# A change to a kernel

A Trainium2 kernel in raw Bass. Each change is traced through the code before it is run; then its result is given, and at the end why.

## The inputs

From the reference program:

~~~python
kernel_name = 'mk_seq_postln_d1_jaxref_r8_047b36'
_drawn_inputs = setup_inputs
def setup_inputs(seed: int=0):
    np.random.seed(seed)
    _w = jnp.asarray
    def _L0_attn_setup():
        import jax, jax.numpy as jnp
        import numpy as np
        B, T, C = (4, 256, 128)
        NH = 16
        HS = C // NH
        key = jax.random.key(seed)
        k1, k2, k3, k4, k5 = jax.random.split(key, 5)
        s_in = 1.0 / np.sqrt(C)
        x = jax.random.normal(k1, (B, T, C), dtype=jnp.float32)
        w_attn = jax.random.normal(k2, (C, 3 * C), dtype=jnp.float32) * s_in
        b_attn = jnp.zeros((3 * C,), dtype=jnp.float32)
        w_proj = jax.random.normal(k3, (C, C), dtype=jnp.float32) * s_in
        b_proj = jnp.zeros((C,), dtype=jnp.float32)
        return {'x': x, 'w_attn': w_attn, 'b_attn': b_attn, 'w_proj': w_proj, 'b_proj': b_proj}
    _L0_attn_in = _L0_attn_setup()
    def _L0_ffn_setup():
        import jax, jax.numpy as jnp
        import numpy as np
        DIM = 128
        def _reference_tuple_inner(x, W_r, W_k, W_v, mu_r, mu_k):
            B, T, C = x.shape
            x_prev = jnp.concatenate([jnp.zeros((B, 1, C), x.dtype), x[:, :-1, :]], axis=1)
            xr = mu_r * x + (1.0 - mu_r) * x_prev
            xk = mu_k * x + (1.0 - mu_k) * x_prev
            r = jax.nn.sigmoid(jnp.einsum('btc,dc->btd', xr, W_r))
            k = jnp.einsum('btc,dc->btd', xk, W_k)
            k_act = jnp.square(jax.nn.relu(k))
            out = r * jnp.einsum('btc,dc->btd', k_act, W_v)
            new_state = x[:, -1, :]
            return (out, new_state)
        key = jax.random.key(seed)
        ks = jax.random.split(key, 6)
        B, T, C = (8, 256, DIM)
        x = jax.random.normal(ks[0], (B, T, C), dtype=jnp.float32)
        s = 1.0 / np.sqrt(C)
        W_r = jax.random.uniform(ks[1], (C, C), jnp.float32, -s, s)
        W_k = jax.random.uniform(ks[2], (C, C), jnp.float32, -s, s)
        W_v = jax.random.uniform(ks[3], (C, C), jnp.float32, -s, s)
        mu_r = jax.random.uniform(ks[4], (C,), jnp.float32)
        mu_k = jax.random.uniform(ks[5], (C,), jnp.float32)
        return {'x': x, 'W_r': W_r, 'W_k': W_k, 'W_v': W_v, 'mu_r': mu_r, 'mu_k': mu_k}
    _L0_ffn_in = _L0_ffn_setup()
    _d = {'L0_attn_x': _L0_attn_in['x'], 'L0_attn_w_attn': _L0_attn_in['w_attn'], 'L0_attn_b_attn': _L0_attn_in['b_attn'], 'L0_attn_w_proj': _L0_attn_in['w_proj'], 'L0_attn_b_proj': _L0_attn_in['b_proj'], 'L0_ffn_W_r': _L0_ffn_in['W_r'], 'L0_ffn_W_k': _L0_ffn_in['W_k'], 'L0_ffn_W_v': _L0_ffn_in['W_v'], 'L0_ffn_mu_r': _L0_ffn_in['mu_r'], 'L0_ffn_mu_k': _L0_ffn_in['mu_k']}
    _x0 = _d['L0_attn_x']
    _d['L0_attn_x'] = jax.random.normal(jax.random.fold_in(jax.random.key(seed), 1), (8, 512, 128), dtype=_x0.dtype)
    del _x0
    return _d
def setup_inputs(seed=0):
    import zlib
    import numpy as np
    out = dict(_drawn_inputs(seed))
    spreads = {'L0_attn_b_attn': (0.0, 0.1), 'L0_attn_b_proj': (0.0, 0.1)}
    factors = {'L0_ffn_W_r': 3.02, 'L0_ffn_mu_r': 6.064}
    for name, (base, spread) in spreads.items():
        noise = np.random.default_rng([zlib.crc32(name.encode()), seed]).standard_normal(out[name].shape)
        drawn = base * np.exp(spread * noise) if base else spread * noise
        out[name] = jnp.asarray(drawn.astype(out[name].dtype))
    for name, factor in factors.items():
        out[name] = (out[name] * factor).astype(out[name].dtype)
    return out
~~~

## The kernel

This version passes the check below. Parts that the changes do not touch are left out, as marked.

~~~python
from contextlib import ExitStack
import concourse.bass as bass
from concourse import mybir
F32 = mybir.dt.float32
BF16 = mybir.dt.bfloat16
U32 = mybir.dt.uint32
ALU = mybir.AluOpType
ACT = mybir.ActivationFunctionType
AX_X = mybir.AxisListType.X
P = 128
NB, T, C = 8, 512, 128
NH = 16
HD = C // NH
NT = T // P
HG = 4
SLOTS = NH // HG
SCALE = float(HD) ** -0.5
EPS = 1e-5
LOWEST = -3.4e38
MASKED = -1e30
Q_PARTS = (0, 0, 0, 1, 1, 2)
K_PARTS = (0, 1, 2, 0, 1, 0)
MAX_ROW = len(Q_PARTS) * HD
PAIRS = SLOTS // 2
VW = 32
PCOL = (0, 512, 1024, 896)
# ... lines 27 to 29 left out
EX_FILLS = [[(2 * p + h, t) for h, t in fill] for p in range(HG // 2) for fill in EX_PAIR]
MX_FILLS = [[(2 * p + h, t) for h, t in fill] for p in range(HG // 2) for fill in MX_PAIR]
EX_UNITS, MX_UNITS = len(EX_FILLS), len(MX_FILLS)
# ... lines 33 to 52 stand in the diff
        n[SHARED_BANK[name]] += 1
        at[-1, name] = n[SHARED_BANK[name]]
    for b in range(NB):
        for name in SHARED_ORDER:
            prev_missing = b == 0 and name in ("Y1", "ynT", "proj", "x1T", "kT", "r", "kv")
# ... lines 58 to 63 left out
        at[NB, name] = n[SHARED_BANK[name]]
    return at
SHARED_USES = shared_uses()
LOOP_FROM, LOOP_TO = 2, 6
# ... lines 68 to 70 left out
    first = SHARED_USES[LOOP_FROM, name]
    per = SHARED_USES[LOOP_FROM + 1, name] - first
    return (b - LOOP_FROM) * per + first
def wait(eng, sem, value):
    if not isinstance(value, int) or value > 0:
        eng.wait_ge(sem, value)
# ... lines 77 to 80 left out
def block_kernel(nc, x, w_attn, b_attn, w_proj, b_proj, W_r, W_k, W_v, mu_r, mu_k, out):
    with ExitStack() as ctx:
        def sb(name, shape, dt=F32):
            return ctx.enter_context(nc.sbuf_tensor(name, shape, dt))
        def sem(name):
            return ctx.enter_context(nc.semaphore(name))
        ident = sb("ident", [P, P])
# ... lines 88 to 91 left out
        zero_b = sb("zero_b", [2 * NH, T], BF16)
# ... lines 93 to 95 left out
        w_o = sb("w_o", [P, C])
        w_ffn = sb("w_ffn", [P, 3, C])
        w_ffnT = sb("w_ffnT", [P, 3, C])
# ... lines 99 to 104 left out
        mu = [sb(f"mu{i}", [P, 1]) for i in range(2)]
        mu_rest = [sb(f"mu_rest{i}", [P, 1]) for i in range(2)]
        exponent = sb("exponent", [P, NT])
        x_in = [sb(f"x_in{i}", [P, NT, C]) for i in range(2)]
        x_res = [sb(f"x_res{i}", [P, NT, C]) for i in range(2)]
        xT = sb("xT", [P, T])
        q_part = sb("q_part", [P, 3, T], BF16)
        k_part = sb("k_part", [P, 3, T], BF16)
        q_rest = sb("q_rest", [P, T])
        k_rest = sb("k_rest", [P, T])
        q_st = [sb(f"q_st{i}", [P, NH, T], BF16) for i in range(2)]
        k_st = [sb(f"k_st{i}", [P, NH, T], BF16) for i in range(2)]
        vals = [sb(f"vals{i}", [P, NT, NH, VW]) for i in range(2)]
        yn = sb("yn", [P, NT, C])
        ynT = sb("ynT", [P, T])
        h1 = sb("h1", [P, NT, C])
        x1 = sb("x1", [P, NT, C])
        mix_cur = [sb(f"mix_cur{i}", [P, T]) for i in range(2)]
        mix_prev = [sb(f"mix_prev{i}", [P, T]) for i in range(2)]
        mixT = [sb(f"mixT{i}", [P, T]) for i in range(2)]
        gate = sb("gate", [P, NT, C])
        relu = sb("relu", [P, T])
        kact = sb("kact", [P, T])
        gated = sb("gated", [P, NT, C])
        h2 = sb("h2", [P, NT, C])
        o_sb = sb("o_sb", [P, NT, C])
        stats = [sb(f"stats{i}", [P, NT, 6]) for i in range(2)]
        mv = [sb(f"mv{i}", [P, NT, 2]) for i in range(2)]
        var_eps = [sb(f"var_eps{i}", [P, NT]) for i in range(2)]
        rstd = [sb(f"rstd{i}", [P, NT]) for i in range(2)]
# ... lines 135 to 140 left out
        rden = sb("rden", [P, NT, HG, 2])
        def bank_of(name):
            return ctx.enter_context(nc.psum_tensor(name, [P, T], F32))
        mx_ps = [bank_of(f"mx_ps{i}") for i in range(MX_BANKS)]
        ex_ps = [bank_of(f"ex_ps{i}") for i in range(EX_BANKS)]
        pv_ps = bank_of("pv_ps")
# ... lines 147 to 153 left out
        consts_v = sem("consts_v")
        ones_stacked = [sem(f"ones_stacked{i}") for i in range(2)]
        q_stacked, k_stacked = sem("q_stacked"), sem("k_stacked")
# ... lines 157 to 161 left out
        pv_done, yT_done, rden_done = sem("pv_done"), sem("yT_done"), sem("rden_done")
# ... lines 163 to 165 left out
        mid = [sem("q_mid"), sem("k_mid")]
        low = [sem("q_low"), sem("k_low")]
        xres_ready = sem("xres_ready")
        bn = [sem("bn1"), sem("bn2")]
        mean_var = [sem("mean_var1"), sem("mean_var2")]
        var_ready = [sem("var_ready1"), sem("var_ready2")]
        rstd_ready = [sem("rstd_ready1"), sem("rstd_ready2")]
        x1_done, o_done, h2_done = sem("x1_done"), sem("o_done"), sem("h2_done")
# ... lines 174 to 179 stand in the diff
        Q_DMAS = 16 * (len(Q_PARTS) + 1)
        K_DMAS = 16 * len(K_PARTS)
        def fixed(b):
            return isinstance(b, int)
        def has_prev(b):
            return not fixed(b) or b >= 1
        def has_next(b):
            return not fixed(b) or b <= NB - 2
        def exists(b, g):
            return not fixed(b) or 0 <= SLOTS * b + g < NB * SLOTS
        def over_sequences(eng, body):
# ... lines 191 to 195 left out
            for b in range(LOOP_TO, NB):
                body(b, b % 2)
        def wait_full(eng, name, b):
            i = SHARED_BANK[name]
            wait(eng, sh_full[i], shared_use(name, b))
# ... lines 201 to 219 stand in the diff
                sp.dma_start(q_st[par][MAX_ROW:MAX_ROW + 2, first::SLOTS, :],
                             m_rows[:, :]).then_inc(rows_stacked, 16)
            def store(b):
                wait(sp, o_done, b * NT + NT)
                sp.dma_start(out_d[b], o_sb[:, :, :]).then_inc(stored, 16)
# ... lines 225 to 230 left out
            for w, wd in enumerate((W_r, W_k, W_v)):
                sp.dma_start(w_ffn[:, w, :], wd).then_inc(w_loaded, 16)
            sp.dma_start(w_o[:, :], w_proj).then_inc(w_loaded, 16)
            sp.dma_start(b_v[:, :], b_attn[2 * C:3 * C].rearrange("(p a) -> p a", a=1)).then_inc(vecs_loaded, 16)
            sp.dma_start(b_o[:, :], b_proj.partition_broadcast(P)).then_inc(vecs_loaded, 16)
            for i, m in enumerate((mu_r, mu_k)):
# ... lines 237 to 250 stand in the diff
                    if g == 0:
                        if not fixed(b) or b >= 2:
                            wait_read(sp, "proj", b - 1)
                        sp.dma_start(x_res[par][:, :, :], x_d[b]).then_inc(xres_loaded[par], 16)
                    if exists(b, g + 1):
# ... lines 256 to 263 left out
                    elif g == 1 and has_next(b):
                        for which in range(2):
                            stack(which, 2, b + 1, 1 - par)
                    if g == 2 and (not fixed(b) or b >= 2):
                        store(b - 2)
                    if g == 3 and (not fixed(b) or b + 2 < NB):
                        wait_read(sp, "xT", b - 1)
# ... lines 271 to 278 stand in the diff
            def bank(name, b):
                i = SHARED_BANK[name]
                wait(pe, sh_read[i], shared_use(name, b) - 1)
                return sh_ps[i], sh_full[i]
            def transpose4(name, b, src):
                ps, full = bank(name, b)
                for t in range(NT):
                    last = pe.transpose(ps[:, t * P:(t + 1) * P], src(t), ident[:, :])
                last.then_inc(full, 1)
            def product4(name, b, lhs, rhs):
                ps, full = bank(name, b)
                for t in range(NT):
                    last = mm(ps[:, t * P:(t + 1) * P], lhs[:, t * P:(t + 1) * P], rhs, start=True, stop=True)
# ... lines 292 to 354 left out
            def attention_transposed(step_b):
                wait_read(pe, "Y1", step_b)
                transpose4("ynT", step_b, lambda t: yn[:, t, :])
            def project(step_b):
                wait_read(pe, "ynT", step_b)
                product4("proj", step_b, ynT, w_o[:, :])
            def x1_transposed(step_b, b):
                wait(pe, x1_done, b * NT + NT)
                transpose4("x1T", step_b, lambda t: x1[:, t, :])
            def ffn_in(step_b, b):
                wait(pe, mixed, b * 2 + 1)
                product("kT", step_b, w_ffnT[:, 1, :], mixT[1][:, :])
            def ffn_gate(step_b, b):
                wait(pe, mixed, b * 2 + 2)
                product4("r", step_b, mixT[0], w_ffnT[:, 0, :])
            def ffn_out(step_b, b):
                wait(pe, kact_done, b + 1)
                product4("kv", step_b, kact, w_ffnT[:, 2, :])
# ... lines 373 to 378 left out
            pe.wait_ge(w_loaded, 64)
            ps, full = bank("wT", -1)
# ... lines 381 to 387 stand in the diff
            pe.wait_ge(ones_stacked[0], 16)
            for u in range(MX_UNITS):
# ... lines 390 to 395 left out
            def body(b, par):
                for g in range(SLOTS):
                    for step in range(STEPS):
# ... lines 399 to 405 left out
                        if step in PV_AT and exists(b, g - 1):
                            if g:
# ... lines 408 to 452 stand in the diff
                ps, read = wait_full(act, name, b)
                act.activation(dst, ps[0:dst.shape[0], 0:cols], ACT.Copy).then_inc(read, 1)
            def exps(b, g, u):
                if u == 0:
                    wait(act, pv_done, b * SLOTS + (g - 1))
                wait(act, ex_full, b * (SLOTS * EX_UNITS) + (g * EX_UNITS + u + 1))
                src = ex_ps[u % EX_BANKS][:, :]
                (h, t), *more = EX_FILLS[u]
                if (h + 1, t) in more:
                    src = src.rearrange("p (h q) -> p h q", h=2)
                    dst = probs[g % 2][:, h:h + 2, PCOL[t]:PCOL[t] + T - t * P]
# ... lines 464 to 469 left out
            def sums(b, j):
                wait(act, pv_done, b * SLOTS + (2 * j + 2))
                if j == 1:
                    wait_full(act, "Y0", b)
                elif has_prev(b):
                    wait_full(act, "Y1", b)
                act.activation(yT[:, :], pv_ps[:, :], ACT.Copy).then_inc(yT_done, 1)
            q_and_k = (("q", q_part, q_rest, b_q), ("k", k_part, k_rest, b_k))
            def highs(i, step_b, b):
                name, part, _, bias = q_and_k[i]
                wait(act, (q_stacked, k_stacked)[i], b * (Q_DMAS, K_DMAS)[i])
                ps, _ = wait_full(act, name, step_b)
                act.activation(part[:, 0, :], ps[:, :], ACT.Identity, bias=bias[:, 0:1]).then_inc(high[i], 1)
            def mids(i, step_b, b):
                name, part, rest, _ = q_and_k[i]
                wait_read(act, name, step_b)
                act.activation(part[:, 1, :], rest[:, :], ACT.Copy).then_inc(mid[i], 1)
# ... lines 487 to 503 left out
            def rectify(step_b):
                ps, read = wait_full(act, "kT", step_b)
                act.activation(relu[:, :], ps[:, :], ACT.Relu).then_inc(read, 1)
            def gates(step_b):
                ps, read = wait_full(act, "r", step_b)
                act.activation(gate[:, :, :], ps[:, :].rearrange("p (t c) -> p t c", t=NT), ACT.Tanh, scale=0.5
                               ).then_inc(read, 1)
# ... lines 511 to 514 left out
            mids(0, -1, 0)
            mids(1, -1, 0)
            act.wait_ge(consts_g, 12)
            values(-1, 0, 0)
# ... lines 519 to 562 stand in the diff
                filled = b * (SLOTS * MX_UNITS) + (g * MX_UNITS + u + 1)
                (h, t), *more = MX_FILLS[u]
# ... lines 565 to 572 left out
                src = mx_ps[u % MX_BANKS][:, 0:n * heads].rearrange("p (h k) -> p h k", h=heads)
# ... lines 574 to 582 left out
            def rests(i, step_b, b):
                name, part, rest, bias = (("q", q_part, q_rest, b_q), ("k", k_part, k_rest, b_k))[i]
                wait(dve, high[i], b + 1)
                wait(dve, low[i], b)
                ps, read = wait_full(dve, name, step_b)
                dve.scalar_tensor_tensor(out=rest[:, :], in0=ps[:, :], scalar=bias[:, 0:1], in1=part[:, 0, :],
                                         op0=ALU.add, op1=ALU.subtract).then_inc(read, 1)
            def normalise(name, step_b, b, j):
# ... lines 591 to 593 left out
                dve.reciprocal(r, y[:, :, 2 * HD:2 * HD + 2]).then_inc(rden_done, 1)
                wait(dve, rden_done, b * PAIRS + (j + 1))
                if j == 0 and has_prev(b):
                    wait_full(dve, "ynT", step_b)
# ... lines 598 to 613 stand in the diff
                wait(dve, xres_ready, b + 1)
                wait(dve, x1_done, b * NT)
# ... lines 616 to 648 stand in the diff
                dve.tensor_scalar(mu_rest[i][:, :], mu[i][:, :], -1.0, 1.0, ALU.mult, ALU.add).then_inc(consts_v, 1)
            dve.wait_ge(b_qk_loaded, 32)
            rests(0, -1, 0)
            rests(1, -1, 0)
            dve.memset(q_st[1][:, :, :].bitcast(U32), 0).then_inc(consts_v, 1)
# ... lines 654 to 660 left out
            def body(b, par):
                for g in range(SLOTS):
                    for step in range(STEPS):
                        if exists(b, g + 2):
                            if g < 2:
# ... lines 666 to 690 stand in the diff
                        else:
# ... lines 692 to 705 stand in the diff
                wait_apart(pool, exp_done, b * (SLOTS * EX_UNITS) + (g * EX_UNITS + 5 * pair + 5), passed_g)
                for t in range(NT):
# ... lines 708 to 717 stand in the diff
                                   b_out[:, :].unsqueeze(1).to_broadcast([P, NT, C]), ALU.add).then_inc(xres_ready, 1)
            def deviations(i, b):
                wait(pool, mean_var[i], b * NT + NT)
                wait_apart(pool, (x1_done, o_done)[i], b * NT, passed_g)
# ... lines 722 to 734 stand in the diff
                    pool.memset(dst[:, :, s, 2 * HD + s:2 * HD + s + 1], 1.0).then_inc(consts_g, 1)
            def squares(step_b):
                wait_read(pool, "kT", step_b)
                pool.tensor_tensor(kact[:, :], relu[:, :], relu[:, :], ALU.mult).then_inc(kact_done, 1)
# ... lines 739 to 755 left out
            pool.affine_select(out=mask_wide[:, T - P:T], in_=mask_wide[:, T - P:T], compare_op=ALU.is_ge,
                               fill=MASKED, base=0, pattern=[[-1, P]], channel_multiplier=1).then_inc(mask_ready, 1)
# ... lines 758 to 764 stand in the diff
            ones_column(1)
            pool.memset(exponent[:, :], -0.5).then_inc(consts_g, 1)
            for i in range(2):
# ... lines 768 to 795 stand in the diff
    import numpy as _np
# ... lines 797 to 810 left out
~~~

## The check

Each version is built for the chip and then run in the instruction-level simulator with its race detector on. The run must end, and the outputs must be finite and agree with the reference within bounds. A version can fail by a data race, a semaphore race, a deadlock, NaN or inf, wrong values, a read of memory that it has not written, or a refusal by the build. The simulator fills memory that was never written with NaN and refuses most reads of bytes that still belong to an earlier tile.

## Change 1, to the kernel above

~~~diff
--- before.py
+++ after.py
@@ -33,20 +33,25 @@
 STEPS = MX_UNITS
 EX_AT = {p * len(MX_PAIR) + i: p * len(EX_PAIR) + i for p in range(HG // 2) for i in range(len(EX_PAIR))}
 PV_AT = {2: 0, 4: 1, 6: 2, 8: 3}
+PE_AT = {"maxT0": 2, "maxT1": 15, "maxT2": 26, "maxT3": 39, "xT": 3, "q": 7, "k": 9, "v": 22, "Y0": 35,
+         "Y1": 12, "ynT": 16, "proj": 20, "x1T": 30, "kT": 38, "r": 41, "kv": 44}
+ACT_AT = {"maxT0": 3, "maxT1": 16, "maxT2": 27, "maxT3": 40, "xT": 5, "q": 8, "k": 12, "q_mid": 13, "k_mid": 15,
+          "v": 23, "sums0": 33, "sums1": 10, "ynT": 18, "share0": 31, "share1": 32, "share2": 34, "share3": 36,
+          "kT": 39, "r": 42}
+DVE_AT = {"Y0": 37, "Y1": 14, "q": 10, "k": 13, "add1": 21, "stats1": 22, "stats1b": 23, "aggregates1": 24,
+          "norm1": 27, "norm1b": 28, "gated": 45, "add2": 45, "stats2": 46, "stats2b": 47, "aggregates2": 0,
+          "norm2": 3, "norm2b": 4}
+POOL_AT = {"deviations2": 0, "residual": 0, "q_low": 3, "k_low": 3, "deviations1": 6, "mix1": 7, "mix0": 9,
+           "squares": 9}
 MX_BANKS = 3
 EX_BANKS = 2
 def head_of(g, h):
     return h * SLOTS + g
-SHARED_ORDER = (
-    "maxT0 xT q k Y1 "
-    "ynT maxT1 proj "
-    "x1T maxT2 v Y0 kT "
-    "r maxT3 kv"
-).split()
+SHARED_ORDER = sorted(PE_AT, key=PE_AT.get)
 HEAD_ORDER = "xT q k v wT bp maxT3".split()
-TAIL_ORDER = "Y1 ynT proj x1T kT r kv".split()
-SHARED_BANK = dict.fromkeys("maxT0 q Y1 maxT1 x1T Y0 r kv wT".split(), 0) | \
-    dict.fromkeys("xT k ynT proj maxT2 v kT maxT3 bp".split(), 1)
+TAIL_ORDER = ["Y1"]
+SHARED_BANK = dict.fromkeys("maxT0 q Y1 maxT1 proj maxT2 Y0 maxT3 kv wT".split(), 0) | \
+    dict.fromkeys("xT k ynT v x1T kT r bp".split(), 1)
 def shared_uses():
     n, at = [0, 0], {}
     for name in HEAD_ORDER:
@@ -174,6 +179,12 @@
         key_shares, mixed = sem("key_shares"), sem("mixed")
         kact_done = sem("kact_done")
         stored = sem("stored")
+        yn_half, ynT_half, proj_half = sem("yn_half"), sem("ynT_half"), sem("proj_half")
+        ynT_copied, h1_half, x1T_half = sem("ynT_copied"), sem("h1_half"), sem("x1T_half")
+        prev_half, mixed_half, kT_half = sem("prev_half"), sem("mixed_half"), sem("kT_half")
+        relu_half = sem("relu_half")
+        kact_half, r_half, gate_half = sem("kact_half"), sem("r_half"), sem("gate_half")
+        kv_half, gated_half, h2_half = sem("kv_half"), sem("gated_half"), sem("h2_half")
         passed_v, passed_g, passed_s = sem("passed_v"), sem("passed_g"), sem("passed_s")
         x_d = x.rearrange("b (t p) c -> b p t c", p=P)
         out_d = out.rearrange("b (t p) c -> b p t c", p=P)
@@ -201,19 +212,25 @@
             return sh_ps[i], sh_read[i]
         def wait_read(eng, name, b):
             wait(eng, sh_read[SHARED_BANK[name]], shared_use(name, b))
+        ynT_ps, proj_ps, x1T_ps = mx_ps
+        kT_ps, kv_ps = ex_ps
+        r_ps = pv_ps
+        HALF = T // 2
+        half_tiles = lambda half: range(half * NT // 2, (half + 1) * NT // 2)
+        half_cols = lambda half: slice(half * HALF, (half + 1) * HALF)
         block = ctx.enter_context(nc.Block())
         @block.sync
         def _(sp):
             def stack(which, part, b, par):
                 if part == 0:
                     wait_apart(sp, exp_done, (b - 1) * (SLOTS * EX_UNITS), passed_s)
+                if which == 0 and part == 0:
+                    sp.dma_start(q_st[par][MAX_ROW:MAX_ROW + 2, :, :], zero_b[:, :]).then_inc(q_stacked, 16)
                 st, part_of, sem_of = ((q_st[par], q_part, q_stacked), (k_st[par], k_part, k_stacked))[which]
                 wait(sp, (high, mid, low)[part][which], b + 1)
                 for band, band_part in enumerate((Q_PARTS, K_PARTS)[which]):
                     if band_part == part:
                         sp.dma_start(st[band * HD:(band + 1) * HD, :, :], part_of[:, part, :]).then_inc(sem_of, 16)
-                if which == 0 and part == 0:
-                    sp.dma_start(st[MAX_ROW:MAX_ROW + 2, :, :], zero_b[:, :]).then_inc(q_stacked, 16)
             def stack_maxima(b, par, g, step_b, name):
                 wait_read(sp, name, step_b)
                 first = head_of(g, 0)
@@ -237,14 +254,14 @@
                 sp.dma_start(mu[i][:, :], m.rearrange("(p a) -> p a", a=1)).then_inc(vecs_loaded, 16)
             sp.wait_ge(consts_g, 5)
             sp.dma_start(k_st[0][MAX_ROW:MAX_ROW + 2, :, :], neg_one[:, :]).then_inc(ones_stacked[0], 16)
-            sp.wait_ge(consts_v, 1)
+            sp.wait_ge(consts_v, 4)
             for part in range(3):
                 for which in range(2):
                     stack(which, part, 0, 0)
             sp.dma_start(x_in[1][:, :, :], x_d[1]).then_inc(xin_loaded[1], 16)
             sp.wait_ge(consts_g, 13)
             sp.dma_start(k_st[1][MAX_ROW:MAX_ROW + 2, :, :], neg_one[:, :]).then_inc(ones_stacked[1], 16)
-            sp.wait_ge(consts_v, 7)
+            sp.wait_ge(consts_v, 8)
             stack_maxima(0, 0, 0, -1, "maxT3")
             def body(b, par):
                 for g in range(SLOTS):
@@ -271,8 +288,12 @@
                         sp.dma_start(x_in[par][:, :, :], x_d[b + 2]).then_inc(xin_loaded[par], 16)
             over_sequences(sp, body)
             store(NB - 2)
-            store(NB - 1)
-            sp.wait_ge(stored, 16 * NB)
+            for half in range(2):
+                tiles = half_tiles(half)
+                sp.wait_ge(o_done, (NB - 1) * NT + tiles.stop)
+                sp.dma_start(out_d[NB - 1][:, tiles.start:tiles.stop, :], o_sb[:, tiles.start:tiles.stop, :]
+                             ).then_inc(stored, 16)
+            sp.wait_ge(stored, 16 * (NB + 1))
         @block.tensor
         def _(pe):
             mm = pe.matmul
@@ -381,7 +402,7 @@
             for w in range(3):
                 last = pe.transpose(ps[:, w * P:(w + 1) * P], w_ffn[:, w, :], ident[:, :])
             last.then_inc(full, 1)
-            pe.wait_ge(consts_v, 4)
+            pe.wait_ge(consts_v, 5)
             ps, full = bank("bp", -1)
             mm(ps[:, 0:C], b_v_wide[:, :], w_o[:, :], start=True, stop=True).then_inc(full, 1)
             pe.wait_ge(consts_g, 9)
@@ -408,45 +429,69 @@
                                 weighted_values(b, par, g - 1, PV_AT[step])
                             else:
                                 weighted_values(b - 1, 1 - par, SLOTS - 1, PV_AT[step])
-                        if step == 3 and exists(b, g + 1):
+                        at = g * STEPS + step
+                        if at == PE_AT[f"maxT{g}"] and exists(b, g + 1):
                             max_transposed(f"maxT{g}", b, b, g + 1)
-                        if (g, step) == (2, 10):
+                        if at == PE_AT["Y0"]:
                             back_to_rows("Y0", b, b, 0)
                         if has_next(b):
-                            if (g, step) == (0, 4):
+                            if at == PE_AT["xT"]:
                                 x_transposed(b, b + 1, 1 - par)
-                            elif (g, step) == (0, 6):
+                            if at == PE_AT["q"]:
                                 queries(b)
-                            elif (g, step) == (0, 8):
+                            if at == PE_AT["k"]:
                                 keys(b)
-                            elif (g, step) == (2, 7):
+                            if at == PE_AT["v"]:
                                 values(b)
                         if has_prev(b):
-                            if (g, step) == (0, 10):
+                            if at == PE_AT["Y1"]:
                                 back_to_rows("Y1", b, b - 1, 1)
-                            elif (g, step) == (1, 1):
+                            if at == PE_AT["ynT"]:
                                 attention_transposed(b)
-                            elif (g, step) == (1, 4):
+                            if at == PE_AT["proj"]:
                                 project(b)
-                            elif (g, step) == (2, 2):
+                            if at == PE_AT["x1T"]:
                                 x1_transposed(b, b - 1)
-                            elif (g, step) == (2, 11):
+                            if at == PE_AT["kT"]:
                                 ffn_in(b, b - 1)
-                            elif (g, step) == (3, 1):
+                            if at == PE_AT["r"]:
                                 ffn_gate(b, b - 1)
-                            elif (g, step) == (3, 5):
+                            if at == PE_AT["kv"]:
                                 ffn_out(b, b - 1)
             over_sequences(pe, body)
             last_b = NB - 1
             for t in range(NT):
                 weighted_values(last_b, last_b % 2, SLOTS - 1, t)
             back_to_rows("Y1", NB, last_b, 1)
-            attention_transposed(NB)
-            project(NB)
-            x1_transposed(NB, last_b)
-            ffn_in(NB, last_b)
-            ffn_gate(NB, last_b)
-            ffn_out(NB, last_b)
+            for half in range(2):
+                pe.wait_ge(yn_half, half + 1)
+                for t in half_tiles(half):
+                    last = pe.transpose(ynT_ps[:, t * P:(t + 1) * P], yn[:, t, :], ident[:, :])
+                last.then_inc(ynT_half, 1)
+            for half in range(2):
+                pe.wait_ge(ynT_copied, half + 1)
+                for t in half_tiles(half):
+                    last = mm(proj_ps[:, t * P:(t + 1) * P], ynT[:, t * P:(t + 1) * P], w_o[:, :], start=True, stop=True)
+                last.then_inc(proj_half, 1)
+            for half in range(2):
+                pe.wait_ge(x1_done, last_b * NT + half_tiles(half).stop)
+                for t in half_tiles(half):
+                    last = pe.transpose(x1T_ps[:, t * P:(t + 1) * P], x1[:, t, :], ident[:, :])
+                last.then_inc(x1T_half, 1)
+            for half in range(2):
+                cols = half_cols(half)
+                pe.wait_ge(mixed_half, 2 * half + 1)
+                mm(kT_ps[:, cols], w_ffnT[:, 1, :], mixT[1][:, cols], start=True, stop=True).then_inc(kT_half, 1)
+                pe.wait_ge(mixed_half, 2 * half + 2)
+                for t in half_tiles(half):
+                    last = mm(r_ps[:, t * P:(t + 1) * P], mixT[0][:, t * P:(t + 1) * P], w_ffnT[:, 0, :],
+                              start=True, stop=True)
+                last.then_inc(r_half, 1)
+                pe.wait_ge(kact_half, half + 1)
+                for t in half_tiles(half):
+                    last = mm(kv_ps[:, t * P:(t + 1) * P], kact[:, t * P:(t + 1) * P], w_ffnT[:, 2, :],
+                              start=True, stop=True)
+                last.then_inc(kv_half, 1)
         @block.scalar
         def _(act):
             def copy(name, b, dst, cols=T):
@@ -519,44 +564,60 @@
             copy("wT", -1, w_ffnT[:, :, :].rearrange("p w c -> p (w c)"), 3 * C)
             max_rows("maxT3", -1, 0)
             act.wait_ge(consts_g, 16)
-            act.wait_ge(consts_v, 6)
+            act.wait_ge(consts_v, 7)
             def body(b, par):
                 for g in range(SLOTS):
                     for step in range(STEPS):
                         if step in EX_AT:
                             exps(b, g, EX_AT[step])
-                        if step == 4 and exists(b, g + 1):
+                        at = g * STEPS + step
+                        if at == ACT_AT[f"maxT{g}"] and exists(b, g + 1):
                             max_rows(f"maxT{g}", b, b * SLOTS + (g + 1))
-                        if (g, step) == (2, 9):
+                        if at == ACT_AT["sums0"]:
                             sums(b, 0)
+                        if at == ACT_AT["sums1"] and has_prev(b):
+                            sums(b - 1, 1)
                         if has_next(b):
-                            if (g, step) == (0, 5):
+                            if at == ACT_AT["xT"]:
                                 copy("xT", b, xT[:, :])
-                            elif (g, step) in ((0, 7), (0, 9)):
-                                highs((step - 7) // 2, b, b + 1)
-                            elif (g, step) in ((0, 10), (1, 1)):
-                                mids(g, b, b + 1)
-                            elif (g, step) == (2, 8):
+                            for i, name in enumerate(("q", "k")):
+                                if at == ACT_AT[name]:
+                                    highs(i, b, b + 1)
+                                if at == ACT_AT[f"{name}_mid"]:
+                                    mids(i, b, b + 1)
+                            if at == ACT_AT["v"]:
                                 values(b, b + 1, 1 - par)
                         if has_prev(b):
-                            if (g, step) == (0, 9):
-                                sums(b - 1, 1)
-                            elif (g, step) == (1, 2):
+                            if at == ACT_AT["ynT"]:
                                 copy("ynT", b, ynT[:, :])
-                            elif g == 2 and step in (3, 5, 6, 7):
-                                share((3, 5, 6, 7).index(step), b, b - 1)
-                            elif (g, step) == (3, 0):
+                            for i in range(4):
+                                if at == ACT_AT[f"share{i}"]:
+                                    share(i, b, b - 1)
+                            if at == ACT_AT["kT"]:
                                 rectify(b)
-                            elif (g, step) == (3, 2):
+                            if at == ACT_AT["r"]:
                                 gates(b)
             over_sequences(act, body)
             last_b = NB - 1
             sums(last_b, 1)
-            copy("ynT", NB, ynT[:, :])
-            for i in range(4):
-                share(i, NB, last_b)
-            rectify(NB)
-            gates(NB)
+            for half in range(2):
+                cols = half_cols(half)
+                act.wait_ge(ynT_half, half + 1)
+                act.activation(ynT[:, cols], ynT_ps[:, cols], ACT.Copy).then_inc(ynT_copied, 1)
+            for half in range(2):
+                first = max(half * HALF, 1)
+                act.wait_ge(x1T_half, half + 1)
+                for i in (1, 0):
+                    act.activation(mix_prev[i][:, first:(half + 1) * HALF], x1T_ps[:, first - 1:(half + 1) * HALF - 1],
+                                   ACT.Copy, scale=mu_rest[i][:, 0:1]).then_inc(prev_half, 1)
+            for half in range(2):
+                tiles, cols = half_tiles(half), half_cols(half)
+                act.wait_ge(kT_half, half + 1)
+                act.activation(relu[:, cols], kT_ps[:, cols], ACT.Relu).then_inc(relu_half, 1)
+                act.wait_ge(r_half, half + 1)
+                act.activation(gate[:, tiles.start:tiles.stop, :],
+                               r_ps[:, half_cols(half)].rearrange("p (t c) -> p t c", c=C), ACT.Tanh, scale=0.5
+                               ).then_inc(gate_half, 1)
         @block.vector
         def _(dve):
             def reduce_maxima(b, g, u):
@@ -598,16 +659,17 @@
                 dst = yn[:, :, :].rearrange("p t (h g d) -> p (t h) g d", h=HG, d=HD)[:, :, 2 * j:2 * j + 2, :]
                 dve.tensor_tensor(dst, y[:, :, 0:2 * HD].rearrange("p i (s d) -> p i s d", s=2),
                                   r.unsqueeze(3).to_broadcast([P, NT * HG, 2, HD]), ALU.mult).then_inc(read, 1)
-            def statistics(i, b, src):
+            def statistics(i, b, src, tiles):
+                for t in tiles:
+                    dve.bn_stats(stats[i][:, t, :], src[:, t, :]).then_inc(bn[i], 1)
+            def aggregates(i, b):
                 wait(dve, rstd_ready[i], b)
-                for t in range(NT):
-                    dve.bn_stats(stats[i][:, t, :], src[:, t, :]).then_inc(bn[i], 1)
                 wait_apart(dve, bn[i], b * NT + NT, passed_v)
                 for t in range(NT):
                     dve.bn_aggr(mv[i][:, t, :], stats[i][:, t, :]).then_inc(mean_var[i], 1)
-            def normed(i, b, src, dst, done):
+            def normed(i, b, src, dst, done, tiles):
                 wait(dve, rstd_ready[i], b + 1)
-                for t in range(NT):
+                for t in tiles:
                     dve.tensor_scalar(dst[:, t, :], src[:, t, :], mv[i][:, t, 0:1], rstd[i][:, t:t + 1],
                                       ALU.subtract, ALU.mult).then_inc(done, 1)
             def attention_added(step_b, b, par):
@@ -616,33 +678,39 @@
                 ps, read = wait_full(dve, "proj", step_b)
                 dve.tensor_tensor(h1[:, :, :], ps[:, :].rearrange("p (t c) -> p t c", t=NT), x_res[par][:, :, :],
                                   ALU.add).then_inc(read, 1)
-            def attention_statistics(step_b, b):
+            def attention_statistics(step_b, b, tiles=range(NT)):
                 wait_read(dve, "proj", step_b)
-                statistics(0, b, h1)
-            def attention_normed(step_b, b):
+                statistics(0, b, h1, tiles)
+            def attention_aggregates(b):
+                aggregates(0, b)
+            def attention_normed(step_b, b, tiles=range(NT)):
                 wait(dve, h2_done, b)
-                normed(0, b, h1, x1, x1_done)
-            def ffn_added(step_b, b):
+                normed(0, b, h1, x1, x1_done, tiles)
+            def ffn_gated(step_b, b):
                 wait(dve, o_done, b * NT)
                 ps, read = wait_full(dve, "kv", step_b)
                 wait_read(dve, "r", step_b)
                 dve.scalar_tensor_tensor(out=gated[:, :, :], in0=gate[:, :, :], scalar=1.0,
                                          in1=ps[:, :].rearrange("p (t c) -> p t c", t=NT),
                                          op0=ALU.add, op1=ALU.mult).then_inc(read, 1)
+            def ffn_added(step_b, b):
                 wait_read(dve, "kv", step_b)
                 dve.scalar_tensor_tensor(out=h2[:, :, :], in0=gated[:, :, :], scalar=0.5, in1=x1[:, :, :],
                                          op0=ALU.mult, op1=ALU.add).then_inc(h2_done, 1)
-            def ffn_statistics(b):
+            def ffn_statistics(b, tiles=range(NT)):
                 wait(dve, h2_done, b + 1)
-                statistics(1, b, h2)
-            def ffn_normed(b):
+                statistics(1, b, h2, tiles)
+            def ffn_aggregates(b):
+                aggregates(1, b)
+            def ffn_normed(b, tiles=range(NT)):
                 wait(dve, stored, b * 16)
-                normed(1, b, h2, o_sb, o_done)
-            dve.memset(q_st[0][:, :, :].bitcast(U32), 0).then_inc(consts_v, 1)
+                normed(1, b, h2, o_sb, o_done, tiles)
+            dve.memset(q_st[0][:, 0:NH // 2, :].bitcast(U32), 0).then_inc(consts_v, 1)
             dve.wait_ge(w_in_loaded, 16)
             for i, w in enumerate((w_q, w_k)):
                 dve.tensor_copy(w[:, :].rearrange("p (d h) -> p d h", d=HD),
                                 w_in[:, i * C:(i + 1) * C].rearrange("p (h d) -> p d h", d=HD)).then_inc(consts_v, 1)
+            dve.memset(q_st[0][:, NH // 2:NH, :].bitcast(U32), 0).then_inc(consts_v, 1)
             dve.wait_ge(vecs_loaded, 64)
             dve.tensor_copy(b_v_wide[:, :], b_v[:, 0:1].to_broadcast([P, P])).then_inc(consts_v, 1)
             for i in range(2):
@@ -666,25 +734,43 @@
                                 reduce_maxima(b, g + 2, step)
                             else:
                                 reduce_maxima(b + 1, g - 2, step)
-                        if (g, step) == (2, 11):
+                        at = g * STEPS + step
+                        if at == DVE_AT["Y0"]:
                             normalise("Y0", b, b, 0)
-                        if has_next(b) and (g, step) in ((0, 8), (0, 10)):
-                            rests((step - 8) // 2, b, b + 1)
-                        if (g, step) == (0, 3) and (not fixed(b) or b >= 2):
-                            ffn_normed(b - 2)
+                        if has_next(b):
+                            for i, name in enumerate(("q", "k")):
+                                if at == DVE_AT[name]:
+                                    rests(i, b, b + 1)
+                        if not fixed(b) or b >= 2:
+                            if at == DVE_AT["aggregates2"]:
+                                ffn_aggregates(b - 2)
+                            if at == DVE_AT["norm2"]:
+                                ffn_normed(b - 2, (0, 1))
+                            if at == DVE_AT["norm2b"]:
+                                ffn_normed(b - 2, (2, 3))
                         if has_prev(b):
-                            if (g, step) == (0, 11):
+                            if at == DVE_AT["Y1"]:
                                 normalise("Y1", b, b - 1, 1)
-                            elif (g, step) == (1, 5):
+                            if at == DVE_AT["add1"]:
                                 attention_added(b, b - 1, 1 - par)
-                            elif (g, step) == (1, 6):
-                                attention_statistics(b, b - 1)
-                            elif (g, step) == (2, 0):
-                                attention_normed(b, b - 1)
-                            elif (g, step) == (3, 6):
+                            if at == DVE_AT["stats1"]:
+                                attention_statistics(b, b - 1, (0, 1))
+                            if at == DVE_AT["stats1b"]:
+                                attention_statistics(b, b - 1, (2, 3))
+                            if at == DVE_AT["aggregates1"]:
+                                attention_aggregates(b - 1)
+                            if at == DVE_AT["norm1"]:
+                                attention_normed(b, b - 1, (0, 1))
+                            if at == DVE_AT["norm1b"]:
+                                attention_normed(b, b - 1, (2, 3))
+                            if at == DVE_AT["gated"]:
+                                ffn_gated(b, b - 1)
+                            if at == DVE_AT["add2"]:
                                 ffn_added(b, b - 1)
-                            elif (g, step) == (3, 8):
-                                ffn_statistics(b - 1)
+                            if at == DVE_AT["stats2"]:
+                                ffn_statistics(b - 1, (0, 1))
+                            if at == DVE_AT["stats2b"]:
+                                ffn_statistics(b - 1, (2, 3))
                     if exists(b, g + 2):
                         if g < 2:
                             max_parts(b, g + 2, f"maxT{g}", b)
@@ -692,14 +778,68 @@
                             max_parts(b + 1, g - 2, f"maxT{g}", b)
             over_sequences(dve, body)
             last_b = NB - 1
+            ffn_aggregates(last_b - 1)
             ffn_normed(last_b - 1)
-            normalise("Y1", NB, last_b, 1)
-            attention_added(NB, last_b, last_b % 2)
-            attention_statistics(NB, last_b)
-            attention_normed(NB, last_b)
-            ffn_added(NB, last_b)
-            ffn_statistics(last_b)
-            ffn_normed(last_b)
+            y_ps, _ = wait_full(dve, "Y1", NB)
+            y = y_ps[:, :].rearrange("p (t h w) -> p (t h) w", t=NT, h=HG)
+            rec = rden[:, :, :, :].rearrange("p t h s -> p (t h) s")
+            dve.reciprocal(rec, y[:, :, 2 * HD:2 * HD + 2]).then_inc(rden_done, 1)
+            dve.wait_ge(rden_done, NB * PAIRS)
+            for half in range(2):
+                part = slice(half * NT * HG // 2, (half + 1) * NT * HG // 2)
+                dst = yn[:, :, :].rearrange("p t (h g d) -> p (t h) g d", h=HG, d=HD)[:, part, SLOTS - 2:SLOTS, :]
+                dve.tensor_tensor(dst, y[:, part, 0:2 * HD].rearrange("p i (s d) -> p i s d", s=2),
+                                  rec[:, part, :].unsqueeze(3).to_broadcast([P, NT * HG // 2, 2, HD]), ALU.mult
+                                  ).then_inc(yn_half, 1)
+            def sum_statistics(i, half, total, total_done):
+                tiles = half_tiles(half)
+                dve.wait_ge(total_done, half + 1)
+                for t in tiles:
+                    dve.bn_stats(stats[i][:, t, :], total[:, t, :]).then_inc(bn[i], 1)
+                dve.wait_ge(bn[i], last_b * NT + tiles.stop)
+                for t in tiles:
+                    dve.bn_aggr(mv[i][:, t, :], stats[i][:, t, :]).then_inc(mean_var[i], 1)
+            def half_normed(i, half, total, dst, done):
+                dve.wait_ge(rstd_ready[i], last_b + half + 1)
+                for t in half_tiles(half):
+                    dve.tensor_scalar(dst[:, t, :], total[:, t, :], mv[i][:, t, 0:1], rstd[i][:, t:t + 1],
+                                      ALU.subtract, ALU.mult).then_inc(done, 1)
+            dve.wait_ge(xres_ready, NB)
+            for half in range(2):
+                tiles = half_tiles(half)
+                dve.wait_ge(proj_half, half + 1)
+                dve.tensor_tensor(h1[:, tiles.start:tiles.stop, :],
+                                  proj_ps[:, half_cols(half)].rearrange("p (t c) -> p t c", c=C),
+                                  x_res[last_b % 2][:, tiles.start:tiles.stop, :], ALU.add).then_inc(h1_half, 1)
+                sum_statistics(0, half, h1, h1_half)
+            for half in range(2):
+                half_normed(0, half, h1, x1, x1_done)
+            for half in range(2):
+                for n, i in enumerate((1, 0)):
+                    dve.wait_ge(prev_half, 2 * half + n + 1)
+                    cols = half_cols(half)
+                    dve.scalar_tensor_tensor(out=mixT[i][:, cols], in0=x1T_ps[:, cols], scalar=mu[i][:, 0:1],
+                                             in1=mix_prev[i][:, cols], op0=ALU.mult, op1=ALU.add
+                                             ).then_inc(mixed_half, 1)
+            for half in range(2):
+                cols = half_cols(half)
+                dve.wait_ge(relu_half, half + 1)
+                dve.tensor_tensor(kact[:, cols], relu[:, cols], relu[:, cols], ALU.mult).then_inc(kact_half, 1)
+            for half in range(2):
+                tiles = half_tiles(half)
+                here = slice(tiles.start, tiles.stop)
+                dve.wait_ge(kv_half, half + 1)
+                dve.wait_ge(gate_half, half + 1)
+                dve.scalar_tensor_tensor(out=gated[:, here, :], in0=gate[:, here, :], scalar=1.0,
+                                         in1=kv_ps[:, half_cols(half)].rearrange("p (t c) -> p t c", c=C),
+                                         op0=ALU.add, op1=ALU.mult).then_inc(gated_half, 1)
+                dve.wait_ge(gated_half, half + 1)
+                dve.scalar_tensor_tensor(out=h2[:, here, :], in0=gated[:, here, :], scalar=0.5, in1=x1[:, here, :],
+                                         op0=ALU.mult, op1=ALU.add).then_inc(h2_half, 1)
+                sum_statistics(1, half, h2, h2_half)
+            dve.wait_ge(stored, 16 * last_b)
+            for half in range(2):
+                half_normed(1, half, h2, o_sb, o_done)
         @block.gpsimd
         def _(pool):
             def zero_behind(b, g, pair):
@@ -708,10 +848,10 @@
                     blocks = probs[g % 2][:, 2 * pair:2 * pair + 2, PCOL[t]:PCOL[t] + P]
                     pool.affine_select(out=blocks, in_=blocks, compare_op=ALU.is_ge, fill=0.0, base=0,
                                        pattern=[[0, 2], [1, P]], channel_multiplier=-1).then_inc(causal, 1)
-            def lows(b):
-                for i, (part, rest) in enumerate(((q_part, q_rest), (k_part, k_rest))):
-                    wait(pool, mid[i], b + 1)
-                    pool.tensor_tensor(part[:, 2, :], rest[:, :], part[:, 1, :], ALU.subtract).then_inc(low[i], 1)
+            def lows(i, b):
+                part, rest = ((q_part, q_rest), (k_part, k_rest))[i]
+                wait(pool, mid[i], b + 1)
+                pool.tensor_tensor(part[:, 2, :], rest[:, :], part[:, 1, :], ALU.subtract).then_inc(low[i], 1)
             def residual_biased(b, par):
                 wait(pool, xres_loaded[par], (b // 2 + 1) * 16 if fixed(b) else (b - par) * 8 + 16)
                 pool.tensor_tensor(x_res[par][:, :, :], x_res[par][:, :, :],
@@ -722,13 +862,14 @@
                 pool.tensor_scalar(var_eps[i][:, :], mv[i][:, :, 1], EPS, None, ALU.add).then_inc(var_ready[i], 1)
                 wait(pool, var_ready[i], b + 1)
                 pool.tensor_tensor(rstd[i][:, :], var_eps[i][:, :], exponent[:, :], ALU.pow).then_inc(rstd_ready[i], 1)
-            def mix(step_b, b):
+            def mix(i, step_b, b):
+                if i == 1:
+                    wait(pool, key_shares, b + 1)
+                else:
+                    wait_read(pool, "x1T", step_b)
                 if has_prev(b):
-                    wait_full(pool, "r", step_b - 1)
-                wait(pool, key_shares, b + 1)
-                pool.tensor_tensor(mixT[1][:, :], mix_cur[1][:, :], mix_prev[1][:, :], ALU.add).then_inc(mixed, 1)
-                wait_read(pool, "x1T", step_b)
-                pool.tensor_tensor(mixT[0][:, :], mix_cur[0][:, :], mix_prev[0][:, :], ALU.add).then_inc(mixed, 1)
+                    wait_full(pool, ("r", "kT")[i], step_b - 1)
+                pool.tensor_tensor(mixT[i][:, :], mix_cur[i][:, :], mix_prev[i][:, :], ALU.add).then_inc(mixed, 1)
             def ones_column(par):
                 dst = vals[par][:, :, :, :].rearrange("p t (i s) w -> p (t i) s w", s=2)
                 for s in range(2):
@@ -758,7 +899,8 @@
             pool.memset(vals[0][:, :, :, :], 0.0).then_inc(consts_g, 1)
             pool.wait_ge(consts_g, 10)
             ones_column(0)
-            lows(0)
+            lows(0, 0)
+            lows(1, 0)
             pool.memset(k_st[1][:, :, :].bitcast(U32), 0).then_inc(consts_g, 1)
             pool.memset(vals[1][:, :, :, :], 0.0).then_inc(consts_g, 1)
             pool.wait_ge(consts_g, 14)
@@ -768,28 +910,45 @@
                 pool.memset(mix_prev[i][:, 0:1], 0.0).then_inc(consts_g, 1)
             pool.wait_ge(consts_g, 19)
             wait_read(pool, "bp", -1)
+            def others(b, par, at):
+                if at == POOL_AT["deviations2"] and (not fixed(b) or b >= 2):
+                    deviations(1, b - 2)
+                if at == POOL_AT["residual"]:
+                    residual_biased(b, par)
+                if has_next(b):
+                    if at == POOL_AT["q_low"]:
+                        lows(0, b + 1)
+                    if at == POOL_AT["k_low"]:
+                        lows(1, b + 1)
+                if has_prev(b):
+                    if at == POOL_AT["deviations1"]:
+                        deviations(0, b - 1)
+                    if at == POOL_AT["mix1"]:
+                        mix(1, b, b - 1)
+                    if at == POOL_AT["mix0"]:
+                        mix(0, b, b - 1)
+                    if at == POOL_AT["squares"]:
+                        squares(b)
             def body(b, par):
                 for g in range(SLOTS):
-                    if g == 0:
-                        residual_biased(b, par)
-                    elif g == 1 and has_next(b):
-                        lows(b + 1)
-                    elif (g, has_prev(b)) == (3, True):
-                        squares(b)
+                    others(b, par, 3 * g)
                     zero_behind(b, g, 0)
-                    if (g, has_prev(b)) == (1, True):
-                        deviations(0, b - 1)
-                    elif (g, has_prev(b)) == (2, True):
-                        mix(b, b - 1)
-                    elif (g, has_prev(b)) == (3, True):
-                        deviations(1, b - 1)
+                    others(b, par, 3 * g + 1)
                     zero_behind(b, g, 1)
+                    others(b, par, 3 * g + 2)
             over_sequences(pool, body)
             last_b = NB - 1
-            deviations(0, last_b)
-            mix(NB, last_b)
-            squares(NB)
-            deviations(1, last_b)
+            deviations(1, last_b - 1)
+            for i in range(2):
+                for half in range(2):
+                    tiles = half_tiles(half)
+                    here = slice(tiles.start, tiles.stop)
+                    pool.wait_ge(mean_var[i], last_b * NT + tiles.stop)
+                    pool.tensor_scalar(var_eps[i][:, here], mv[i][:, here, 1], EPS, None, ALU.add
+                                       ).then_inc(var_ready[i], 1)
+                    pool.wait_ge(var_ready[i], last_b + half + 1)
+                    pool.tensor_tensor(rstd[i][:, here], var_eps[i][:, here], exponent[:, here], ALU.pow
+                                       ).then_inc(rstd_ready[i], 1)
 _INS = ["L0_attn_x", "L0_attn_w_attn", "L0_attn_b_attn", "L0_attn_w_proj", "L0_attn_b_proj",
         "L0_ffn_W_r", "L0_ffn_W_k", "L0_ffn_W_v", "L0_ffn_mu_r", "L0_ffn_mu_k"]
 def kernel(**inputs):
~~~

### Trace

1. Hunks in order.
- Tables `PE_AT`, `ACT_AT`, `DVE_AT`, `POOL_AT`; `SHARED_ORDER` sorted from `PE_AT`; `TAIL_ORDER = ["Y1"]`; proj moves to bank 0, r and x1T to bank 1.
- Sixteen new `*_half`-type semaphores.
- Aliases: `ynT_ps, proj_ps, x1T_ps = mx_ps`, `kT_ps, kv_ps = ex_ps`, `r_ps = pv_ps`.
- SP: `zero_b` DMA moved ahead of the `high` wait; `consts_v` waits 1→4, 7→8; last store in halves, `stored` final 144.
- PE: `consts_v` 4→5; body by table; tail in halves.
- ACT: `consts_v` 6→7; body by table; tail in halves.
- DVE: statistics split from aggregates; `q_st[0]` memset in two; tail in halves.
- Pool: `lows` and `mix` per index; body by table; `deviations` tail in halves.

2. `consts_v`: memset half (1), two copies (2, 3), memset half (4), `b_v_wide` (5), `mu_rest` (6, 7), `q_st[1]` memset (8). The waits 4, 5, 7, 8 name the same events as before. In the prologue the moved zero DMA follows `sp.wait_ge(consts_v, 4)`, so both memset halves are done. In the body it keeps `wait_apart(sp, exp_done, (b - 1) * ...)` and loses only the `high` wait. `q_stacked` still gets 7 × 16 per sequence, equal to `Q_DMAS`. Whether it stays ordered after the `stack_maxima` writes of b-2 to those rows runs through `exp_done`, whose producers are left out.

3. `STEPS` is not printed as a number; the old code uses step 11 and the tables reach 47, which fits 12 steps × 4 slots. Bank 0 order: maxT0 2, q 7, Y1 12, maxT1 15, proj 20, maxT2 26, Y0 35, maxT3 39, kv 44. Readers: ACT 3; ACT 8 and DVE 10; DVE 14; ACT 16; DVE 21; ACT 27; DVE 37; ACT 40; DVE 45. Bank 1: xT 3, k 9, ynT 16, v 22, x1T 30, kT 38, r 41. Readers: ACT 5; ACT 12 and DVE 13; ACT 18; 23; 31 to 36; 39; 42. Each reader comes after its writer and before the bank's next writer, so the shared banks give no cycle.

4. Pool positions are 3g, 3g+1, 3g+2. `deviations(1, b-2)` at 0 waits `mean_var2 >= (b-2)*4+4`, raised by DVE `ffn_aggregates(b-2)` at 0; `norm2` at 3 waits `rstd_ready2 >= b-1`. For b=2: mean_var2 4, rstd_ready2 1, both reached. `deviations1` at 6 stands before `zero_behind(b, 2, 0)`, needs DVE 24 and feeds DVE 27. `mix1`, at 7, follows `zero_behind(b, 2, 0)` and waits `key_shares` (ACT 31 onward); `zero_behind(b, 2, 1)` comes after it and is needed by `weighted_values(b, 2, ·)` from PE 38. ACT's shares need x1T at PE 30, which needs DVE 28. No cycle in the printed lines; `share` itself is left out. `mix0` at 9 serves PE 41, `squares` serves PE 44.

5. `statistics` lost `wait(dve, rstd_ready[i], b)` to `aggregates`. Can `bn_stats` of b overwrite `stats[i]` under the `bn_aggr` of b-1? `normed(i, b-1)` stands earlier on DVE and waits `rstd_ready[i] >= b`, which Pool raises after `mean_var[i]`; this holds. In `mix`, `wait_full(pool, "kT", step_b - 1)` covers the last reader of `mixT[1]`, and "r" that of `mixT[0]`.

6. Tail counts, last_b = 7. `rstd_ready[i]` is 7 after sequences 0..6; halves give 8, 9, and `half_normed` waits 8, 9. `bn` and `mean_var`: 28 → 30, 32, as waited. `x1_done`, `o_done`: 30, 32. `rden_done` 16 = `NB * PAIRS`. `stored`: 7 × 16 = 112 awaited by DVE, then 144. All agree.

7. Tail order for cycles: PE runs kT0, r0, kv0, kT1, r1, kv1. kv0 waits `kact_half >= 1`; DVE first runs four mixes needing `prev_half` up to 4, which needs only `x1T_half`; then kact0 needs `relu_half >= 1`. DVE's kact1 needs kT1, after kv0, available. Pool's i=0 halves need `mean_var1` 30, 32, both raised before `half_normed`. No deadlock.

8. The aliased banks. Each is `[P, T]` fp32: 512 × 4 = 2048 bytes, one bank; both halves lie in the same bank on all 128 partitions. The Trainium skill, PSUM — Partial Sum Buffer, states that two engines on one bank and quadrant at once collide even at disjoint columns, reads against reads included, and that guarding must be by bank, not address.

9. `ynT_ps`: PE half 0 writes columns 0:256 and raises `ynT_half` to 1. PE half 1 waits only `pe.wait_ge(yn_half, 2)` and writes columns 256:512. ACT waits `act.wait_ge(ynT_half, 1)` and reads `ynT_ps[:, 0:256]`. Is PE's half 1 ordered with ACT's read of half 0? `yn_half` comes from two back-to-back DVE instructions that wait on nothing from ACT. PE's first wait on `ynT_copied` stands after both transposes. ACT's first read waits on value 1 only. Nothing orders the pair: TensorE write and ScalarE read in one bank.

10. `proj_ps`: PE half 1 waits `ynT_copied >= 2`, writes 256:512; DVE reads 0:256 after `proj_half >= 1`. Neither waits for the other; `h1_half` is awaited by DVE alone. Same conflict.

11. `x1T_ps`: PE half 1 waits `x1_done >= 32`; ACT reads 0:255 after `x1T_half >= 1`; unordered. Further, DVE's first mix waits `prev_half >= 1` and reads `x1T_ps[:, 0:256]` while ACT's second activation reads the same bank: a read against a read on two engines. Byte ranges are sound: half 0 writes `mix_prev[:, 1:256]` from 0:255, half 1 writes 256:512 from 255:511, and column 0 is the Pool memset.

12. `kT_ps`: kT1 comes after `kact_half >= 1`, hence after relu0; closed. `r_ps`: r1 waits `mixed_half >= 4` only, while ACT's gate0 reads `r_ps[:, 0:256]`; no PE wait names `gate_half`. Unordered. `kv_ps`: kv1 waits `kact_half >= 2`; DVE's gated0 follows kact1 and reads 0:256 alongside it. Unordered.

13. Earlier users of the aliased banks: ynT0 follows `yn_half`, after DVE's last `reduce_maxima` in program order and after Y1, which follows ACT's `sums(last_b, 1)` read of `pv_ps` and the last `exps`. The DVE link rests on queue position, with lines left out. Operands are legal: each new DVE instruction has one PSUM tensor input, Pool touches SBUF only, matmul outputs are at most 256 columns.

14. Weighing. Counts and order in the body agree and no deadlock appears. In the tail five banks carry unordered accesses by two engines; the first met is PE's half-1 transposes into `ynT_ps` against ACT's copy of half 0, then `proj_ps` and `x1T_ps`. The bytes are disjoint, so a detector working by address alone would let them through; a bank conflict is listed among the failures, so the forecast is a data race at `ynT_ps`.

Verdict before the run: it fails with a data race (chance of passing: 20 in 100).

### Result

The version failed with a data race.

~~~text
PsumBankConflict: PSUM bank conflict (core 0): Activation READ(mx_ps0) and the earlier PE WRITE(mx_ps0) both use PSUM bank 0, partitions 0-31, and nothing orders them: the earlier instruction is PE instruction #2219 and engine Activation is only synchronized with PE instructions through #2217.
Prior Instruction I-3483 :  PE Matmult out=[dt.float32@mx_ps0_set+384:[[512, 128], [1, 128]]] in=[dt.float32@ident_set:[[128, 128], [1, 128]], dt.float32@yn_set+384:[[512, 128], [1, 128]]] start_tensor_calc=True stop_tensor_calc=True is_transpose=True tile_size=(128, 128) tile_position=(0, 0)  update:S[ynT_half]++1
Current Instruction I-4618 : ACT Activation wait:S[ynT_half]>=1 out=[dt.float32@ynT_set:[[512, 128], [1, 256]]] in=[dt.float32@mx_ps0_set:[[512, 128], [1, 256]], 0, 1, 0] func=ActivationFunctionType.Copy  update:S[ynT_copied]++1
~~~

## Trying a fix

Step 9 found it: PE's second-half transposes (`mx_ps0_set+384`) share `mx_ps0` with ACT's first-half copy, which waits only for `S[ynT_half]>=1`. Steps 10 to 12 name the siblings. Separate banks for the halves keep their overlap; x1T's two readers also need an order.

~~~diff
--- before.py
+++ after.py
@@ -213,7 +213,7 @@
         def wait_read(eng, name, b):
             wait(eng, sh_read[SHARED_BANK[name]], shared_use(name, b))
-        ynT_ps, proj_ps, x1T_ps = mx_ps
-        kT_ps, kv_ps = ex_ps
-        r_ps = pv_ps
+        ynT_ps, proj_ps, x1T_ps = (mx_ps[0], mx_ps[1]), (mx_ps[2], ex_ps[0]), (ex_ps[1], pv_ps)
+        kT_ps = mx_ps[0]
+        r_ps, kv_ps = (mx_ps[1], mx_ps[2]), (ex_ps[0], ex_ps[1])
         HALF = T // 2
         half_tiles = lambda half: range(half * NT // 2, (half + 1) * NT // 2)
@@ -467,15 +467,16 @@
                 pe.wait_ge(yn_half, half + 1)
                 for t in half_tiles(half):
-                    last = pe.transpose(ynT_ps[:, t * P:(t + 1) * P], yn[:, t, :], ident[:, :])
+                    last = pe.transpose(ynT_ps[half][:, t * P:(t + 1) * P], yn[:, t, :], ident[:, :])
                 last.then_inc(ynT_half, 1)
             for half in range(2):
                 pe.wait_ge(ynT_copied, half + 1)
                 for t in half_tiles(half):
-                    last = mm(proj_ps[:, t * P:(t + 1) * P], ynT[:, t * P:(t + 1) * P], w_o[:, :], start=True, stop=True)
+                    last = mm(proj_ps[half][:, t * P:(t + 1) * P], ynT[:, t * P:(t + 1) * P], w_o[:, :],
+                              start=True, stop=True)
                 last.then_inc(proj_half, 1)
             for half in range(2):
                 pe.wait_ge(x1_done, last_b * NT + half_tiles(half).stop)
                 for t in half_tiles(half):
-                    last = pe.transpose(x1T_ps[:, t * P:(t + 1) * P], x1[:, t, :], ident[:, :])
+                    last = pe.transpose(x1T_ps[half][:, t * P:(t + 1) * P], x1[:, t, :], ident[:, :])
                 last.then_inc(x1T_half, 1)
             for half in range(2):
@@ -485,10 +486,10 @@
                 pe.wait_ge(mixed_half, 2 * half + 2)
                 for t in half_tiles(half):
-                    last = mm(r_ps[:, t * P:(t + 1) * P], mixT[0][:, t * P:(t + 1) * P], w_ffnT[:, 0, :],
+                    last = mm(r_ps[half][:, t * P:(t + 1) * P], mixT[0][:, t * P:(t + 1) * P], w_ffnT[:, 0, :],
                               start=True, stop=True)
                 last.then_inc(r_half, 1)
                 pe.wait_ge(kact_half, half + 1)
                 for t in half_tiles(half):
-                    last = mm(kv_ps[:, t * P:(t + 1) * P], kact[:, t * P:(t + 1) * P], w_ffnT[:, 2, :],
+                    last = mm(kv_ps[half][:, t * P:(t + 1) * P], kact[:, t * P:(t + 1) * P], w_ffnT[:, 2, :],
                               start=True, stop=True)
                 last.then_inc(kv_half, 1)
@@ -604,10 +605,10 @@
                 cols = half_cols(half)
                 act.wait_ge(ynT_half, half + 1)
-                act.activation(ynT[:, cols], ynT_ps[:, cols], ACT.Copy).then_inc(ynT_copied, 1)
-            for half in range(2):
-                first = max(half * HALF, 1)
+                act.activation(ynT[:, cols], ynT_ps[half][:, cols], ACT.Copy).then_inc(ynT_copied, 1)
+            for half in range(2):
+                first, stop = half * HALF, min((half + 1) * HALF, T - 1)
                 act.wait_ge(x1T_half, half + 1)
                 for i in (1, 0):
-                    act.activation(mix_prev[i][:, first:(half + 1) * HALF], x1T_ps[:, first - 1:(half + 1) * HALF - 1],
+                    act.activation(mix_prev[i][:, first + 1:stop + 1], x1T_ps[half][:, first:stop],
                                    ACT.Copy, scale=mu_rest[i][:, 0:1]).then_inc(prev_half, 1)
             for half in range(2):
@@ -617,5 +618,5 @@
                 act.wait_ge(r_half, half + 1)
                 act.activation(gate[:, tiles.start:tiles.stop, :],
-                               r_ps[:, half_cols(half)].rearrange("p (t c) -> p t c", c=C), ACT.Tanh, scale=0.5
+                               r_ps[half][:, half_cols(half)].rearrange("p (t c) -> p t c", c=C), ACT.Tanh, scale=0.5
                                ).then_inc(gate_half, 1)
         @block.vector
@@ -810,5 +811,5 @@
                 dve.wait_ge(proj_half, half + 1)
                 dve.tensor_tensor(h1[:, tiles.start:tiles.stop, :],
-                                  proj_ps[:, half_cols(half)].rearrange("p (t c) -> p t c", c=C),
+                                  proj_ps[half][:, half_cols(half)].rearrange("p (t c) -> p t c", c=C),
                                   x_res[last_b % 2][:, tiles.start:tiles.stop, :], ALU.add).then_inc(h1_half, 1)
                 sum_statistics(0, half, h1, h1_half)
@@ -816,8 +817,8 @@
                 half_normed(0, half, h1, x1, x1_done)
             for half in range(2):
-                for n, i in enumerate((1, 0)):
-                    dve.wait_ge(prev_half, 2 * half + n + 1)
+                dve.wait_ge(prev_half, 2 * half + 2)
+                for i in (1, 0):
                     cols = half_cols(half)
-                    dve.scalar_tensor_tensor(out=mixT[i][:, cols], in0=x1T_ps[:, cols], scalar=mu[i][:, 0:1],
+                    dve.scalar_tensor_tensor(out=mixT[i][:, cols], in0=x1T_ps[half][:, cols], scalar=mu[i][:, 0:1],
                                              in1=mix_prev[i][:, cols], op0=ALU.mult, op1=ALU.add
                                              ).then_inc(mixed_half, 1)
@@ -832,5 +833,5 @@
                 dve.wait_ge(gate_half, half + 1)
                 dve.scalar_tensor_tensor(out=gated[:, here, :], in0=gate[:, here, :], scalar=1.0,
-                                         in1=kv_ps[:, half_cols(half)].rearrange("p (t c) -> p t c", c=C),
+                                         in1=kv_ps[half][:, half_cols(half)].rearrange("p (t c) -> p t c", c=C),
                                          op0=ALU.add, op1=ALU.mult).then_inc(gated_half, 1)
                 dve.wait_ge(gated_half, half + 1)
~~~

Each half of ynT, proj, x1T, r and kv gets its own bank. ACT now shifts columns 0:256 and 256:511 separately, so no read crosses halves, and DVE waits for both ACT reads. Reuse follows `ynT_copied`, `x1_done` or `mixed_half`; kT stays closed by `kact_half`. All semaphore totals stay. The remaining risk is a release of an old bank in left-out lines, or a hidden fault elsewhere in the tail; a pass is likely. Chance of passing: 83 in 100.

The patched version passed the check.

The run confirms that the patched version passes the check in the simulator; it was not run on a chip. The patch cures the fault: the halves of ynT, proj, x1T, r and kv now lie in separate banks, and kT keeps one bank, closed by `kact_half`. ACT and DVE still read the same x1T bank within a half, and there a wait gives the order: `dve.wait_ge(prev_half, 2 * half + 2)` holds DVE's mix of `mixT[1]` until ACT's second read is done, which gives up that overlap. No run tested the proj, x1T, r and kv hunks alone.

## Why change 1 failed

The rule that decides the case is that two engines may not use one PSUM bank and quadrant unordered, even at disjoint columns. The message and the Trainium skill, PSUM — Partial Sum Buffer, agree on it. That page reports an error status and mostly wrong reads on trn2, so on a chip the run goes wrong where the two accesses overlap in time.

In the body, `bank()` protected the shared banks with `wait(pe, sh_read[i], shared_use(name, b) - 1)`. The new tail bypasses it.

The trace in hindsight. Step 9 decided it, on the rule of step 8. The doubt in step 14 about a detector "working by address alone" is settled: the check goes by bank and partitions.

The "five banks" of step 14 is right: steps 9 to 12 leave five open and close `kT_ps`. The patched version keeps kT in one bank and passes, which agrees with that. Step 14 is false in "a bank conflict is listed among the failures": the check lists a data race and does not name a bank conflict, and the run counted the conflict as a data race. Step 13 is false in "one PSUM tensor input": the new DVE instructions have at most one, and the squaring of `relu` has none, so its conclusion stands. Step 1 leaves out that maxT2 and maxT3 also move to bank 0, where step 3 counts them.

Steps 2, 4 and 13 rested on left-out lines, and step 3 inferred 12 steps per slot. The patched version leaves the body tables, waits and counts of steps 2 to 4 unchanged, which clears them in the simulator. It reassigns most of the banks of step 13, so it bears on that step only in part. The conflicts of steps 10 to 12 were mended together with that of step 9, and no run reported one of them.

To carry over. When a stage is split into column halves so that TensorE writes one half while ScalarE or VectorE reads the other, check whether both halves lie in one 2 KiB PSUM bank on the same 32-partition quadrants. If they do, each half needs its own bank, or a wait that orders the second write against the first read. The same holds for any two of these engines on one bank and quadrant, two readers included, as with ACT and DVE on x1T.
